# A change to a kernel

A Trainium2 kernel in raw Bass. Each change is traced through the code before it is run; then its result is given, and at the end why.

## The inputs

From the reference program:

~~~python
kernel_name = 'mk_gnn_preln_d2_gnn_r8_4a5d30'
~~~

The reference program's inputs, by name, type and shape:

~~~text
x: float32 [6250, 256]
src: int32 [106250]
dst: int32 [106250]
edge_attr_4: float32 [106250, 4]
edge_attr_8: float32 [106250, 8]
node_vec1: float32 [6250, 1]
L0_gnn_W_sc0: float32 [64, 64]
L0_gnn_W_sc1: float32 [64, 64]
L0_gnn_W_lin1_0: float32 [64, 64]
L0_gnn_W_lin1_1: float32 [64, 64]
L0_gnn_fc_w0: float32 [8, 64]
L0_gnn_fc_w1: float32 [64, 256]
L0_gnn_W_lin2_0: float32 [128, 64]
L0_gnn_W_lin2_1: float32 [128, 64]
L1_gnn_W0: float32 [256, 256]
L1_gnn_al0: float32 [4, 64]
L1_gnn_ar0: float32 [4, 64]
L1_gnn_b0: float32 [256]
L1_gnn_W1: float32 [256, 256]
L1_gnn_al1: float32 [4, 64]
L1_gnn_ar1: float32 [4, 64]
L1_gnn_b1: float32 [256]
~~~

## The kernel

This version passes the check below. Parts that the changes do not touch are left out, as marked.

~~~python
from contextlib import ExitStack
import concourse.bass as bass
from concourse import mybir
F32 = mybir.dt.float32
I32 = mybir.dt.int32
ACT = mybir.ActivationFunctionType
ALU = mybir.AluOpType
AX = mybir.AxisListType
P = 128
N = 6250
E = 106250
D = 256
MUL = 64
HEADS = 4
HF = D // HEADS
NBAS = 8
RN = 64
G = 8
GE = G * P
NG = -(-E // GE)
NTILES = NG * G
EP = NG * GE
NW = 128
NB = 4
TW = NW // NB
PB = 2 * P
NPB = 2 * -(-(N + NW) // (2 * PB))
NC = NPB * PB
NT = NC // P
SPARE = NC - NW
QV = 3
# ... lines 32 to 34 left out
REAL = NPB - 1
MIN_QUADS, MAX_QUADS = -(-NG // 4), -(-(NG + N // TW) // 4)
TR = G * HEADS
LANES = HEADS * (G + 1)
SCRATCH = 9476
ZW = D + 2 * HEADS
# ... lines 41 to 43 left out
INV_M = MUL ** -0.5
C_S = 0.3826834261417389
C_X = 0.9238795042037964
OUT_SCALE = C_X * (2 * MUL) ** -0.5 / 4.0 * RN ** -0.5
# ... lines 48 to 51 left out
def allocate(nc, ctx, io):
    m = Mem()
    m.io = io
# ... lines 55 to 57 left out
    def dram(name, shape, dt=F32):
        return nc.dram_tensor(name, shape, dt, kind="Internal").ap()
    m.h_rows = dram("h_rows", (NC, D))
    m.x_skip = dram("x_skip", (NC, D))
# ... lines 62 to 68 stand in the diff
    m.places = dram("places", (VT, P, PLACES))
    m.nodes = sb("nodes", [P, 5 * NC])
    m.scratch = sb("scratch", [P, SCRATCH])
    m.src = sb("src_sb", [P, NTILES], I32)
    m.dst = sb("dst_sb", [P, NTILES], I32)
    m.sh = sb("sh_sb", [P, NTILES * 4])
# ... lines 75 to 85 left out
    m.fc1 = sb("fc1_sb", [P, 4 * MUL])
    m.lin1 = sb("lin1_sb", [P, 2, 4 * MUL])
    m.lin2 = sb("lin2_sb", [P, 2, MUL])
    m.wz = [sb(f"wz{l}", [P, 2, ZW]) for l in range(2)]
    m.bias = [sb(f"bias{l}", [P, 2]) for l in range(2)]
    m.headsel = sb("headsel", [HEADS, 2, P])
    m.eps = sb("eps", [P, 1])
    m.lane_sel = sb("lane_sel", [LANES, P + HEADS])
    m.fac_mask = sb("fac_mask", [LANES, 3])
    m.perm = sb("perm", [LANES, 2 * LANES])
    m.lane_low = sb("lane_low", [LANES, 1])
    return m
def table_group(m, v):
    return m.tab[0:1, bass.ds(v, 1)]
def table_base(m, v):
    return m.tab[0:1, bass.ds(v + (VT + 1), 1)]
# ... lines 102 to 105 left out
def load_columns(eng, m, v):
    return eng.value_load(m.tab[0:1, bass.ds(v + (2 * VT + 1), 1)], min_val=0, max_val=NW)
def load_block(eng, m, quad):
    return eng.value_load(m.tab[0:1, bass.ds(quad + (3 * VT + 1), 1)], min_val=0, max_val=NPB - 1)
def load_rest(eng, m, last_quad):
    first = eng.value_load(m.tab[0:1, bass.ds(last_quad + (3 * VT + 1 + QT), 1)], min_val=0, max_val=REAL - 1)
    lead = eng.value_load(m.tab[0:1, bass.ds(last_quad + (3 * VT + 1 + 2 * QT), 1)], min_val=1, max_val=MAX_QUADS)
    return first, lead
def load_last_quad(eng, m):
# ... lines 115 to 120 stand in the diff
def rows_of(t, n):
    return t[bass.ds(n * PB, PB), :].rearrange("(t p) d -> p t d", p=P)
def tile(a, w=D):
    return a[:, 0:2 * w].rearrange("p (t d) -> p t d", t=2)
def chunks(a, c=2):
    return a.rearrange("p (c n) -> p c n", c=c)
def front_stage(nc, m):
    io = m.io
    V = nc.vector
    with ExitStack() as ctx:
        def sem(name):
            return m.sems.enter_context(nc.semaphore("fr_" + name))
        def ps(name):
            return ctx.enter_context(nc.psum_tensor("fr_" + name, [P, 512], F32))
        areas = [[m.nodes, 4 * NC, 5 * NC], [m.scratch, 0, SCRATCH]]
# ... lines 136 to 141 left out
        b.x = [part(P, PAIRS) for _ in range(X_SLOTS)]
        b.h = [part(P, PAIRS) for _ in range(2)]
        b.hT = [part(P, 2 * PB) for _ in range(2)]
        b.rows = [part(P, PAIRS) for _ in range(ROW_SLOTS)]
# ... lines 146 to 172 left out
        flags = part(NG, (G + 1) * (P + 1))
        whole = part(NG, 2 * G)
        runs = part(NG, 2 * LANES)
# ... lines 176 to 178 left out
        done_by = part(1, QT + 1)
        att_col = part(P, 8)
        head_of = part(P, 2 * HEADS)
        att_sel = part(P, 8 * HEADS)
# ... lines 183 to 190 stand in the diff
        (s_ends, s_edges, s_dstrows, s_lin1, s_nvec, s_w, s_zero, s_blank, s_ident, s_iota, s_lanes, s_heads, s_sel, s_dve, s_pairs,
         s_first, s_places, s_bc, s_tab, s_tabback, s_flags, s_attT, s_att_wT, s_att, s_att_out) = [
            sem(n) for n in ("ends", "edges", "dstrows", "lin1", "nvec", "weights", "zeroed", "blank", "ident", "iota", "lanes",
                             "heads", "sel", "dve", "pairs", "first", "places", "rows_broadcast", "table_stored", "table_loaded",
# ... lines 195 to 199 left out
        def _(sp):
            def load(n):
                r = n % X_SLOTS
                if n >= X_SLOTS:
                    sp.wait_ge(st_skip[r], 16 * (n // X_SLOTS))
# ... lines 205 to 221 stand in the diff
                sp.dma_start(line[:, GE:GE + 2], rows_at[1][:, 0:2]).then_inc(s_dstrows, 16)
            def table_out():
                sp.wait_ge(s_dve, TABLE_DONE)
                for k in range(3):
# ... lines 226 to 228 left out
                             step[:, 6 * QV:7 * QV]).then_inc(s_tab, 16)
            def table_in():
                sp.wait_ge(s_tab, 4 * 16)
                sp.dma_start(m.tab[:, 0:VT], m.steps_i[0:1, :]).then_inc(s_tabback, 16)
# ... lines 233 to 251 stand in the diff
                elif n == 2:
                    weight(m.fc1[0:RN, :], io["fc_w1"])
                    weight(m.fc1[RN:2 * RN, :], io["fc_w1"])
# ... lines 255 to 275 stand in the diff
                sp.dma_start(pairs_of(m.h_rows, n), b.rows[r]).then_inc(st_rows[r], 16)
                sp.wait_ge(s_skip, 2 * n + 2)
                r = n % X_SLOTS
                sp.dma_start(pairs_of(m.x_skip, n), b.x[r]).then_inc(st_skip[r], 16)
# ... lines 280 to 304 stand in the diff
                nc.gpsimd.iota(iota_i[:, 0:1], [[0, 1]], base=0, channel_multiplier=1)
                nc.gpsimd.iota(m.cols[:], [[1, TW]], base=0, channel_multiplier=0, allow_small_or_imprecise_dtypes=True)
                nc.gpsimd.iota(wide_cols, [[1, NW]], base=0, channel_multiplier=0, allow_small_or_imprecise_dtypes=True)
                nc.gpsimd.iota(gcols, [[1, NG]], base=0, channel_multiplier=0, allow_small_or_imprecise_dtypes=True)
                nc.gpsimd.iota(vcol, [[1, QV]], base=0, channel_multiplier=QV,
                               allow_small_or_imprecise_dtypes=True).then_inc(s_iota, 1)
                nc.gpsimd.memset(runs, LOW)
                nc.gpsimd.memset(flags, 0.0).then_inc(s_iota, 1)
            def lanes():
# ... lines 314 to 322 left out
                fwd, bwd = [m.perm[:, k * LANES:(k + 1) * LANES].rearrange("r (h e) -> r h e", h=HEADS) for k in range(2)]
# ... lines 324 to 328 left out
                EACH = LANES // HEADS
                spread = m.lane_sel[:, 0:P].rearrange("r (a f) -> r a f", a=2)
                half = m.fac_mask[:, 0:2]
                nc.gpsimd.affine_select(out=spread, in_=spread, compare_op=ALU.not_equal, fill=1.0, base=0,
                                        pattern=[[-EACH, 2], [0, HF]], channel_multiplier=1)
                nc.gpsimd.affine_select(out=half, in_=half, compare_op=ALU.is_ge, fill=LOW, base=0,
# ... lines 335 to 338 left out
                nc.gpsimd.affine_select(out=half, in_=half, compare_op=ALU.is_ge, fill=LOW, base=2 * EACH - 1,
# ... lines 340 to 342 left out
            def heads():
                nc.gpsimd.memset(head_of, 0.0).then_inc(s_heads, 1)
                pool.wait_ge(s_heads, 1)
                for half in range(2):
                    for c in range(2):
                        at = c * HEADS + 2 * c + half
                        ins = nc.gpsimd.memset(head_of[half * MUL:half * MUL + MUL, at:at + 1], 1.0)
                    ins.then_inc(s_heads, 1)
                    pool.wait_ge(s_heads, half + 2)
            def attention():
                pool.wait_ge(s_w, 16 * WEIGHTS)
                nc.gpsimd.tensor_tensor(
                    att_sel.rearrange("p (a c h) -> p a c h", a=4, c=2),
                    att_col.rearrange("p (a c o) -> p a c o", a=4, o=1).broadcast_to([P, 4, 2, HEADS]),
# ... lines 357 to 363 stand in the diff
                pool.wait_ge(s_mv, n + 1)
                nc.gpsimd.tensor_scalar(b.nm[r], b.mv[r][:, 0:1], -1.0, None, ALU.mult).then_inc(s_nm, 1)
                if n >= 2:
                    pool.wait_ge(s_pT, n - 1)
                mean = b.mv[r][:, 2:3]
                nc.gpsimd.tensor_scalar(h[:, 0:MUL], x[:, 0:MUL], mean, 0.0, ALU.subtract, ALU.max)
                nc.gpsimd.tensor_scalar(h[:, MUL:D].rearrange("p (c v) -> p c v", c=3),
                                        x[:, MUL:D].rearrange("p (v c) -> p c v", c=3), mean, 0.0,
                                        ALU.subtract, ALU.max).then_inc(s_h_pool, 1)
            nc.gpsimd.memset(m.ident[:], 0.0).then_inc(s_blank, 1)
            pool.wait_ge(s_blank, 1)
# ... lines 375 to 391 stand in the diff
                pe.wait_ge(s_ident, 1)
                pe.wait_ge(s_nvec, 16)
                for t in range(2):
                    for half in range(2):
                        ins = nc.tensor.matmul(ps_rows[half * MUL:half * MUL + MUL, t * NPB:(t + 1) * NPB],
                                               m.ident[:, t::2], m.nvec[:, half:NT:2], start=True, stop=True,
# ... lines 398 to 405 left out
            def att_transposes(l):
                if l == 0:
                    pe.wait_ge(s_w, 16 * WEIGHTS)
                    pe.wait_ge(s_dve, TABLE_DONE)
                    pe.wait_ge(s_places, 1)
                else:
                    pe.wait_ge(s_att_wT, 1)
                for c in range(2):
                    for o in range(2):
                        ins = nc.tensor.transpose(ps_first[:, c * D + o * P:c * D + (o + 1) * P],
                                                  m.wz[l][:, o, c * P:(c + 1) * P], m.ident[:])
                ins.then_inc(s_attT, 1)
            def att_terms(l):
                pe.wait_ge(s_att_wT, l + 1)
                pe.wait_ge(s_sel, 1)
                terms = att_sel.rearrange("p (l k c h) -> p l k c h", l=2, k=2, c=2)
                for o in range(2):
                    for c in range(2):
                        at = (2 * l + o) * 2 * HEADS
                        out = ps_rows[:, at:at + 2 * HEADS].rearrange("p (k h) -> p k h", k=2)
                        ins = nc.tensor.matmul(out, wT[:, c * D + o * P:c * D + (o + 1) * P], terms[:, l, :, c, :],
                                               start=(c == 0), stop=(c == 1), skip_group_check=True)
                ins.then_inc(s_att, 1)
            def transposes(n):
                h = tile(b.h[n % 2])
                for t in range(2):
                    pe.wait_ge(s_h if t == 0 else s_h_pool, n + 1)
                    for c in range(2):
                        ins = nc.tensor.transpose(pT[n % 2][:, c * PB + t * P:c * PB + (t + 1) * P],
                                                  h[:, t, c * P:(c + 1) * P], m.ident[:])
                ins.then_inc(s_pT, 1)
            def products(n):
                u = n % 2
                if n == 0:
                    pe.wait_ge(s_lin1, 8 * 16)
                pe.wait_ge(s_hT, n + 1)
                for t in range(2):
                    if n >= 2:
                        pe.wait_ge(s_rows, 2 * (n - 2) + t + 1)
                    for c in range(2):
                        out = pO[u][t][:, :].rearrange("p (k f) -> p k f", k=2)[:, :, c * P:(c + 1) * P]
                        ins = nc.tensor.matmul(out, b.hT[u][:, c * PB + t * P:c * PB + (t + 1) * P],
# ... lines 448 to 455 stand in the diff
                if n == 2:
# ... lines 457 to 466 stand in the diff
            def done(ins):
                count[0] += 1
                ins.then_inc(s_dve, 1)
                dve.wait_ge(s_dve, count[0])
            def statistics(n):
                u, r = n % 2, n % 4
                dve.wait_ge(x_in[n % X_SLOTS], 16 * (n // X_SLOTS + 1))
                x = tile(b.x[n % X_SLOTS])
# ... lines 475 to 481 left out
            def scales(n):
# ... lines 483 to 487 left out
                V.tensor_tensor(b.rz[r].rearrange("p (k t) -> p k t", k=2), z,
                                b.rs[r].rearrange("p (o t) -> p o t", o=1).broadcast_to([P, 2, 2]), ALU.mult).then_inc(s_rz, 1)
            def skip(n, t):
                dve.wait_ge(s_pO, 2 * n + t + 1)
                dve.wait_ge(s_rz, n + 1)
                sk = tile(b.x[n % X_SLOTS])
                zc = b.rz[n % 4][:, 2 + t:3 + t]
                V.scalar_tensor_tensor(sk[:, t, 0:MUL], pO[n % 2][t][:, D:D + MUL], zc, sk[:, t, 0:MUL], ALU.mult, ALU.add)
                V.scalar_tensor_tensor(
                    sk[:, t, MUL:D].rearrange("p (v c) -> p v c", c=3),
                    pO[n % 2][t][:, D + MUL:2 * D].rearrange("p (c v) -> p v c", c=3), zc,
                    sk[:, t, MUL:D].rearrange("p (v c) -> p v c", c=3), ALU.mult, ALU.add).then_inc(s_skip, 1)
            def pair_scales():
                dve.wait_ge(s_pairs, 1)
                z = m.nvec[:, NT:3 * NT].rearrange("p (n k t) -> p n k t", k=2, t=2)
                here = ps_rows[:, 0:2 * NPB].rearrange("p (t n) -> p n t", t=2)
                V.tensor_scalar(z[:, :, 0, :], here, INV_M, None, ALU.mult)
                done(V.tensor_scalar(z[:, :, 1, :], here, C_S * INV_M, None, ALU.mult))
            def step_counts():
# ... lines 507 to 523 left out
                marks["rows"] = count[0]
# ... lines 525 to 528 left out
            def lane_places():
                dve.wait_ge(s_lanes, 2)
                done(V.tensor_reduce(m.lane_low[:], m.perm[:, 0:LANES:G + 1], AX.X, ALU.add))
# ... lines 532 to 541 left out
            def table():
                dve.wait_ge(s_bc, 1)
                cnt, group, base, width, at, low, neg = [step[:, k * QV:(k + 1) * QV] for k in range(7)]
# ... lines 545 to 549 left out
                done(V.tensor_tensor(h, ps_rows[0:VP, 0:NG].rearrange("v (o g) -> v o g", o=1).broadcast_to(over_q),
                                     vcol.rearrange("v (q o) -> v q o", o=1).broadcast_to(over_q), ALU.is_le))
                done(V.tensor_reduce(cnt, h, AX.X, ALU.add))
                done(V.tensor_scalar(group, cnt, -1.0, None, ALU.add))
                done(V.tensor_tensor(h, gcols.rearrange("v (o g) -> v o g", o=1).broadcast_to(over_q),
                                     group.rearrange("v (q o) -> v q o", o=1).broadcast_to(over_q), ALU.is_equal))
                done(V.tensor_tensor(h2, hit.rearrange("v (o q g) -> v o q g", o=1, q=QV).broadcast_to(over_kq),
                                     ps_rows[0:VP, NG:3 * NG].rearrange("v (k o g) -> v k o g", k=2, o=1).broadcast_to(over_kq),
                                     ALU.mult))
                done(V.tensor_reduce(both, h2, AX.X, ALU.add))
                done(V.tensor_tensor(at, vcol, width, ALU.mult))
                done(V.tensor_tensor(at, at, base, ALU.add))
                done(V.tensor_scalar(low, at, float(SPARE), None, ALU.min))
# ... lines 563 to 567 left out
            def edge_flags():
                dve.wait_ge(s_dstrows, 32)
                dve.wait_ge(s_iota, 2)
                at = flags[:, 0:G * (P + 1)].rearrange("g (k j) -> g k j", k=G)
                V.tensor_tensor(at[:, :, 0:P], line[:, 0:GE].rearrange("g (k j) -> g k j", k=G),
                                line[:, 1:GE + 1].rearrange("g (k j) -> g k j", k=G), ALU.not_equal)
                V.tensor_tensor(at[:, :, P], line[:, P:GE + 1:P], line[:, P + 1:GE + 2:P], ALU.not_equal)
                V.tensor_tensor(whole[:, 0:G], line[:, 0:GE:P], line[:, P:GE + 1:P], ALU.not_equal)
                done(V.tensor_tensor(whole[:, G:2 * G], line[:, 1:GE + 1:P], line[:, P + 1:GE + 2:P], ALU.not_equal))
                V.tensor_scalar(flags, flags, LOW, None, ALU.mult)
                run = runs.rearrange("g (d h e) -> g d h e", d=2, h=HEADS)
                V.tensor_scalar(run[:, 0, :, 1:G + 1],
                                whole[:, 0:G].rearrange("g (o k) -> g o k", o=1).broadcast_to([NG, HEADS, G]),
                                LOW, None, ALU.mult)
                done(V.tensor_scalar(run[:, 1, :, 0:G - 1],
                                     whole[:, G + 1:2 * G].rearrange("g (o k) -> g o k", o=1).broadcast_to([NG, HEADS, G - 1]),
                                     LOW, None, ALU.mult))
                marks["flags"] = count[0]
            def second_weights():
                dve.wait_ge(s_w, 16 * WEIGHTS)
                done(V.tensor_scalar(m.lin2[:], m.lin2[:], OUT_SCALE, None, ALU.mult))
                V.tensor_scalar(m.lin2[0:MUL, 0, :], m.lin2[0:MUL, 0, :], INV_SQRT3, None, ALU.mult)
            def block_places():
                dve.wait_ge(s_tabback, 64)
                block_of, first, lead = [m.tab[:, 3 * VT + 1 + k * QT:3 * VT + 1 + (k + 1) * QT] for k in range(3)]
                done(V.tensor_scalar(final_i, m.tab[:, VT + 1:2 * VT + 1:4], PB.bit_length() - 1, None, ALU.arith_shift_right))
# ... lines 594 to 601 left out
                done(V.scalar_tensor_tensor(final, done_by[:, 1:QT + 1], -float(NPB), final, ALU.add, ALU.mult))
                done(V.tensor_scalar(block_of, final, float(REAL), None, ALU.add))
            V.memset(m.lin1[:], 0.0)
            V.memset(m.fc0[:], 0.0).then_inc(s_zero, 1)
            V.memset(m.eps[:], EPS)
# ... lines 607 to 618 stand in the diff
                    skip(n - 3, 1)
                if n == 2:
                    step_counts()
                elif n == 3:
                    node_places()
                elif n == 4:
                    table()
                elif n == 5:
# ... lines 627 to 640 stand in the diff
                var = b.mv[r].rearrange("p (t k) -> p t k", k=2)[:, :, 1]
                nc.scalar.activation(b.sd[r], var, ACT.Sqrt, bias=m.eps[:, 0:1]).then_inc(s_sd, 1)
            def hidden(n):
                x, h = tile(b.x[n % X_SLOTS])[:, 0, :], tile(b.h[n % 2])[:, 0, :]
                act.wait_ge(s_nm, n + 1)
                if n >= 2:
                    act.wait_ge(s_pT, n - 1)
                nc.scalar.activation(h[:, 0:MUL], x[:, 0:MUL], ACT.Relu, bias=b.nm[n % 4])
                nc.scalar.activation(h[:, MUL:D].rearrange("p (c v) -> p c v", c=3),
                                     x[:, MUL:D].rearrange("p (v c) -> p c v", c=3), ACT.Relu, bias=b.nm[n % 4]).then_inc(s_h, 1)
# ... lines 651 to 655 left out
            def rows(n, t):
                r = n % ROW_SLOTS
                act.wait_ge(s_skip, 2 * n + t + 1)
                if t == 0 and n >= ROW_SLOTS:
                    act.wait_ge(st_rows[r], 16 * (n // ROW_SLOTS))
                zs = b.rz[n % 4][:, t:t + 1]
                nc.scalar.activation(tile(b.rows[r])[:, t, :], pO[n % 2][t][:, 0:D], ACT.Copy, scale=zs).then_inc(s_rows, 1)
            def edge_places():
                act.wait_ge(s_first, 1)
                nc.scalar.copy(m.first[:, :, 0:NB], ps_first[:, 0:NB * NG].rearrange("p (g j) -> p g j", j=NB))
                for j in range(NB):
                    at = slice(j * TW, (j + 1) * TW)
                    ins = nc.scalar.copy(m.first[at, :, NB], ps_first[at, j:NB * NG:NB])
                ins.then_inc(s_places, 1)
            def att_columns(l):
                act.wait_ge(s_attT, l + 1)
                if l == 1:
                    act.wait_ge(s_att, 1)
                nc.scalar.copy(wT, ps_first[:, :]).then_inc(s_att_wT, 1)
            def att_weights(l):
                act.wait_ge(s_att, l + 1)
# ... lines 677 to 697 stand in the diff
FLAGS_DONE = TABLE_DONE + 2
def all_steps(eng, last_quad, step):
    with eng.Fori(0, last_quad) as quad:
        for r in range(4):
# ... lines 702 to 705 left out
def stage_sources(nc, act, m, v, idx, idx_ready):
    g = load_group(act, m, v)
    nc.scalar.copy(idx, m.src[:, bass.ds(g * G, G)]).then_inc(idx_ready, 1)
    return g
def stage_places(nc, act, m, v, g, staged, columns, staged_ready):
    first = load_columns(act, m, v)
    minus_base = m.minus_base[:, bass.ds(v, 1)]
    nc.scalar.activation(staged[:, 0:G], m.dst[:, bass.ds(g * G, G)], ACT.Identity, bias=minus_base)
    nc.scalar.activation(staged[:, G:STAGED], m.first[:, bass.ds(g, 1), :].rearrange("p o k -> p (o k)"), ACT.Relu,
                         bias=minus_base)
    nc.scalar.copy(columns, m.pick_cols[:, bass.ds(first, NW)]).then_inc(staged_ready, 1)
# ... lines 717 to 719 left out
def places_row(m, v):
    return m.places[bass.ds(v, 1), :, :].rearrange("o p w -> (o p) w")
def one_hot(hot, k):
    at = ((k % 2) * NB + k // 2) * TW
    return hot[:, at:at + TW]
def conv_stage(nc, m):
    V = nc.vector
    UNIT = 4
    BLOCKS = 8
    with ExitStack() as ctx:
        def sem(name):
            return m.sems.enter_context(nc.semaphore("ce_" + name))
# ... lines 732 to 737 left out
        def nodes_part(width, slots):
            a = [m.nodes[:, free_nodes[0] + u * width:free_nodes[0] + (u + 1) * width] for u in range(slots)]
# ... lines 740 to 746 left out
        msg = nodes_part(UNIT * BLOCKS * MUL, 2)
        sums = nodes_part(BLOCKS * MUL, 1)[0]
        rec = [nodes_part(PLACES, 1)[0], m.lin1[:, :, :].rearrange("p c n -> p (c n)")]
# ... lines 750 to 756 left out
        node.y = nodes_part(4 * PB, 1)[0]
        node.h = node.y[:, 0:2 * D]
        node.x = nodes_part(2 * D, 1)[0]
        node.hT = part(2 * PB, slots=1)[0]
        node.rows = part(2 * ZW, slots=1)[0]
        node.zero = part(1, slots=1)[0]
        node.stat, node.mv, node.sd, node.rs, node.nm = [part(w, slots=1)[0] for w in (12, 4, 2, 2, 2)]
        ps_w = [ctx.enter_context(nc.psum_tensor(f"ce_w{q}", [P, UNIT, 4, MUL], F32)) for q in range(2)]
# ... lines 765 to 771 left out
        second.x, second.hT, second.rows = xg[0][:, 0:2 * D], xg[1][:, 0:2 * PB], xg[2][:, 0:2 * ZW]
# ... lines 773 to 777 left out
        ea8_in = sem("ea8_in")
        st_places = [sem(f"st_places{u}") for u in range(2)]
        x_in, y_in, s_pX, s_x1, s_bn, s_mv, s_sd, s_rs, s_nm, s_h, s_pT, s_hT, s_pZ, s_rows, st_x1, st_hT, st_rows, dve_go = [
            sem("node_" + n) for n in ("x_in", "y", "pX", "x1", "bn", "mv", "sd", "rs", "nm", "h", "pT", "hT", "pZ", "rows",
                                       "st_x1", "st_hT", "st_rows", "dve_go")]
        node_cols = chunks(m.nodes[:, 0:4 * NC], 4)
        got = [sem(f"gathered{u}") for u in range(4)]
        (sp_done, idx_ready, staged_ready, harmonics_ready, pool_go, hid_ps, hid_ready, w_ready, msg_ready, rel_ready, hot_ready,
         hots_ready, pick_ready, unit_summed, sums_ready, summed, added) = [
            sem(n) for n in ("sp_done", "idx_ready", "staged_ready", "harmonics_ready", "pool_go", "hid_ps", "hid_ready", "w_ready",
# ... lines 788 to 791 left out
        def _(sp):
            last_quad = load_last_quad(sp, m)
            def load(v):
                g = load_group(sp, m, v)
                sp.dma_start(ea8, m.io["ea8_t"][bass.ds(g * 2 * NBAS, 2 * NBAS), :]).then_inc(ea8_in, 16)
# ... lines 797 to 799 left out
            def load_x(n, k):
                sp.wait_ge(s_h, k + 1)
                sp.wait_ge(st_x1, k * 16 + 16)
                sp.dma_start(tile(node.x), rows_of(m.x_skip, n)).then_inc(x_in, 16)
            def load_second_x(n, k):
                sp.wait_ge(y_in, k)
                sp.dma_start(tile(second.x), rows_of(m.x_skip, n)).then_inc(x_in, 16)
# ... lines 807 to 809 left out
            def store_hT(n, k, b=node):
                sp.wait_ge(s_hT, k + 1)
                sp.dma_start(m.hT[0][bass.ds(n, 1), :, :].rearrange("o p n -> (o p) n"), b.hT).then_inc(st_hT, 16)
            def store_rows(n, k, b=node):
                sp.wait_ge(s_rows, k * 2 + 4)
                sp.dma_start(rows_of(m.z_rows[0], n), tile(b.rows, ZW)).then_inc(st_rows, 16)
# ... lines 816 to 852 left out
        def _(act):
# ... lines 854 to 863 left out
            def deviation_of(k, b=node):
                act.wait_ge(s_mv, k + 1)
                var = b.mv.rearrange("p (t k) -> p t k", k=2)[:, :, 1]
                nc.scalar.activation(b.sd, var, ACT.Sqrt, bias=m.eps[:, 0:1]).then_inc(s_sd, 1)
            def hidden_state(k, b=node):
                act.wait_ge(s_nm, k + 1)
                for t in range(2):
                    ins = nc.scalar.activation(tile(b.h)[:, t, :], tile(b.x)[:, t, :], ACT.Relu,
                                               bias=b.nm[:, t:t + 1], scale=b.rs[:, t:t + 1])
# ... lines 873 to 878 left out
            def rows(k, t):
                act.wait_ge(s_pZ, k * 2 + (t + 1))
                if t == 0:
                    act.wait_ge(st_rows, k * 16 + 16)
                nc.scalar.copy(node.rows[:, t * ZW:(t + 1) * ZW], ps_node[:, 0:ZW]).then_inc(s_rows, 1)
            def last_rows(k, t, b):
                act.wait_ge(s_pZ, k * 2 + (t + 1))
                if t == 0 and b is node:
                    act.wait_ge(st_rows, k * 16 + 16)
                nc.scalar.copy(b.rows[:, t * ZW:(t + 1) * ZW], b.tables[t][:, 0:ZW]).then_inc(s_rows, 1)
# ... lines 889 to 924 left out
        def _(pool):
            last_quad = load_last_quad(pool, m)
            def step(quad, r, ahead):
                v = quad * 4 + r
                pool.wait_ge(idx_ready, v + 1).then_inc(pool_go, 1)
                for q in range(2):
                    u = (2 * r + q) % 4
                    pool.wait_ge(msg_ready, v * 2 + (q + 1)).then_inc(pool_go, 1)
                    for i in range(UNIT):
                        k = 2 * i + q
                        nc.gpsimd.indirect_dma_start(
                            xg[u][:, i * D:(i + 1) * D], None, m.h_rows,
                            bass.IndirectOffsetOnAxis(ap=idx[r][:, k:k + 1], axis=0)).then_inc(got[u], 16)
            all_steps(pool, last_quad, step)
        @block.tensor
        def _(pe):
            last_quad = load_last_quad(pe, m)
            def hidden(v):
                pe.wait_ge(ea8_in, v * 16 + 16)
                nc.tensor.matmul(ps_hid[:, :], m.fc0[:, :], ea8, start=True, stop=True).then_inc(hid_ps, 1)
            def weights(v, u, q):
# ... lines 946 to 948 left out
                for a in range(2):
                    for half in range(2):
                        rows = slice(half * RN, half * RN + RN)
# ... lines 952 to 955 left out
            def tile_sums(v, u, q):
# ... lines 957 to 960 left out
                for c in range(4):
                    for j in range(NB):
                        blocks = msg[q][:, j * BLOCKS * MUL:(j + 1) * BLOCKS * MUL].rearrange("p (b f) -> p b f", b=BLOCKS)
                        out = ps_part[j * TW:(j + 1) * TW, :].rearrange("p (b f) -> p b f", b=BLOCKS)
                        at = ((q * NB + j) * 4 + c) * TW
                        if c == 0:
                            here, these = out[:, 1:BLOCKS:2, :], blocks[:, 0:4, :]
                        else:
                            here, these = out[:, 0:2 * c + 1:2 * c, :], blocks[:, 3 + c:8:4 - c, :]
# ... lines 970 to 1052 left out
        def _(dve):
# ... lines 1054 to 1103 left out
            def take_sums(n, k, windows, b=node):
# ... lines 1105 to 1107 left out
                at = node_cols[:, :, bass.ds(n * PB, PB)]
                V.tensor_copy(chunks(b.y, 4), at).then_inc(y_in, 1)
            def clear_sums(n, k):
                at = node_cols[:, :, bass.ds(n * PB, PB)]
                dve.wait_ge(y_in, k + 1).then_inc(dve_go, 1)
                V.tensor_copy(at[:, 0:3, :], node.zero.rearrange("p (c o) -> p c o", c=1).broadcast_to([P, 3, PB]))
            def state(n, k, loaded, b=node):
                x = tile(b.x)
                dve.wait_ge(x_in, loaded)
# ... lines 1117 to 1182 left out
def gat_stage(nc, m, layer):
    V = nc.vector
    with ExitStack() as ctx:
        def sem(name):
            return m.sems.enter_context(nc.semaphore(f"ge{layer}_" + name))
# ... lines 1188 to 1210 left out
        seg = [scratch(P + 1, LANES) for u in range(2)]
        run = [scratch(2 * LANES, 1) for u in range(2)]
        state = scratch(2 * LANES, 1)
        ends = scratch(2 * P, LANES)
        start_at = scratch(1, LANES)
        top = scratch(P, LANES)
        raw = scratch(TR)
        score = [scratch(LANES) for u in range(2)]
        diff = [scratch(LANES) for u in range(2)]
        node = Mem()
        node.x, node.h, node.hT, node.skip = [part(2 * PB) for _ in range(4)]
        node.rows = part(2 * ZW)
        node.den = part(PB, HEADS)
        node.zero = part(1)
        fd = [sb(f"fd{u}", [LANES, 1]) for u in range(2)]
        fac = [sb(f"fac{u}", [LANES, 3]) for u in range(2)]
        ps_eT = ps("eT", [LANES, 512])
# ... lines 1228 to 1230 left out
        ps_runs = ps("runs", [P, 512])
# ... lines 1232 to 1234 left out
        second.x, second.h, second.hT, second.skip = [zg[0][:, i * 2 * PB:(i + 1) * 2 * PB] for i in range(4)]
        second.rows = zg[1][:, 0:2 * ZW]
        second.den = zg[1][0:HEADS, 2 * ZW:2 * ZW + PB]
# ... lines 1238 to 1241 left out
        lv = ps_runs[0:1, 0:2 * LANES]
        ini = ps_runs[0:LANES, 128:130]
        ps_max = ps_runs[:, 256:256 + LANES]
# ... lines 1245 to 1247 left out
        (x_in, skip_in, s_max, s_den, s_pR, s_t, s_v, s_neg, s_ex, s_em, s_hT, s_pT, s_pZ, s_rows, st_hT, st_rows) = [
            sem("node_" + n) for n in ("x_in", "skip_in", "max", "den", "pR", "t", "v", "neg", "ex", "em", "hT", "pT", "pZ",
                                       "rows", "st_hT", "st_rows")]
        ROWS = 2 if layer == 0 else 1
        er_in = [sem(f"er_in{r}") for r in range(4)]
        rec_in = [sem(f"places_in{r}") for r in range(4)]
        seg_in = [sem(f"seg_in{u}") for u in range(2)]
        got = [sem(f"gathered{r}") for r in range(4)]
        (sp_done, pe_go, idx_ready, pool_go, hotT_ps, hotT_ready, er4_ps, er4_ready,
         er_ready, raw_ready, score_ready, eT_ready, ends_ready, lv_ready, state_ready, ini_ready, init_ready, fwd_ready,
         max_ready, maxT_ready, diff_ready, ex_ready, rows_scaled, rows_act_ready, half_summed, part_summed, sums_ready, scaled,
         summed, added) = [
            sem(n) for n in ("sp_done", "pe_go", "idx_ready", "pool_go", "hotT_ps", "hotT_ready", "er4_ps", "er4_ready", "er_ready", "raw_ready", "score_ready",
# ... lines 1261 to 1268 left out
        def head_rows(r, k, h):
            at = k * ZW + h * HF
            return zg[r][:, at:at + HF]
        @block.sync
        def _(sp):
            last_quad = load_last_quad(sp, m)
            def load_er(v, r):
                base = load_base(sp, m, v)
                sp.dma_start(erw[r], m.z_rows[layer][bass.ds(base, NW), D + HEADS:ZW]).then_inc(er_in[r], 16)
            def load_places(v, r):
# ... lines 1279 to 1285 stand in the diff
                sp.dma_start(node.x, m.hT[layer][bass.ds(n, 1), :, :].rearrange("o p n -> (o p) n")).then_inc(x_in, 16)
            def load_skip(n, k):
                sp.wait_ge(s_rows, k + 1)
                sp.dma_start(tile(node.skip), rows_of(m.x1_rows, n)).then_inc(skip_in, 16)
            def load_second(n, k):
                sp.wait_ge(s_den, k)
                sp.dma_start(second.x, m.hT[layer][bass.ds(n, 1), :, :].rearrange("o p n -> (o p) n")).then_inc(x_in, 16)
                if layer == 1:
                    sp.dma_start(tile(second.skip), rows_of(m.x1_rows, n)).then_inc(skip_in, 16)
            def store_hT(n, k, b=node):
                sp.wait_ge(s_hT, k + 2)
                sp.dma_start(m.hT[1][bass.ds(n, 1), :, :].rearrange("o p n -> (o p) n"), b.hT).then_inc(st_hT, 16)
            def store_rows(n, k, b=node):
                sp.wait_ge(s_rows, k * ROWS + 2 * ROWS)
                if layer == 0:
                    sp.dma_start(rows_of(m.z_rows[1], n), tile(b.rows, ZW)).then_inc(st_rows, 16)
                else:
                    sp.dma_start(rows_of(m.io["out"], n), tile(b.rows)).then_inc(st_rows, 16)
# ... lines 1304 to 1333 left out
            sp.sem_inc(st_rows, 16)
# ... lines 1335 to 1339 left out
            for u in range(2):
                sp.wait_ge(seg_in[u], last_quad * 64 + 64).then_inc(sp_done, 1)
            with sp.Fori(first, REAL, 2) as n:
# ... lines 1343 to 1350 left out
                for st in (st_hT, st_rows) if layer == 0 else (st_rows,):
                    sp.wait_ge(st, k * 16 + 48).then_inc(sp_done, 1)
        @block.scalar
        def _(act):
# ... lines 1355 to 1358 left out
            def exponential(k, b=node):
# ... lines 1360 to 1364 left out
                nc.scalar.activation(b.ps[:, :], b.h, ACT.Copy, bias=-1.0).then_inc(s_em, 1)
            def rows(k, t):
                act.wait_ge(s_pZ, k * 2 + (t + 1))
                if t == 0:
                    act.wait_ge(st_rows, k * 16 + 16)
                nc.scalar.copy(node.rows[:, t * ZW:(t + 1) * ZW], ps_node[:, 0:ZW]).then_inc(s_rows, 1)
            def last_rows(k, t, b):
                act.wait_ge(s_pZ, k * 2 + (t + 1))
                if t == 0 and b is node:
                    act.wait_ge(st_rows, k * 16 + 16)
                nc.scalar.copy(b.rows[:, t * ZW:(t + 1) * ZW], b.tables[t][:, 0:ZW]).then_inc(s_rows, 1)
# ... lines 1376 to 1379 left out
            def exponentials(v, r, u):
# ... lines 1381 to 1383 left out
                nc.scalar.activation(fac[u][:, :], m.fac_mask[:, :], ACT.Exp, bias=fd[u][:, 0:1]).then_inc(ex_ready, 1)
            exponentials(0, 0, 0)
            def step(quad, r, ahead):
# ... lines 1387 to 1393 left out
                for k in range(1, G, 2):
                    for h in range(HEADS):
                        at = k * ZW + D + h
# ... lines 1397 to 1420 left out
        def _(pool):
            last_quad = load_last_quad(pool, m)
            def step(quad, r, ahead):
                v = quad * 4 + r
                pool.wait_ge(idx_ready, v + 1).then_inc(pool_go, 1)
                for q, released in ((0, half_summed), (1, part_summed)):
                    pool.wait_ge(released, v + 1).then_inc(pool_go, 1)
                    for k in range(q, G, 2):
                        nc.gpsimd.indirect_dma_start(
                            zg[r][:, k * ZW:(k + 1) * ZW], None, m.z_rows[layer],
                            bass.IndirectOffsetOnAxis(ap=idx[r][:, k:k + 1], axis=0)).then_inc(got[r], 16)
# ... lines 1432 to 1434 left out
        def _(pe):
# ... lines 1436 to 1456 left out
            def line_up(v):
                pe.wait_ge(ends_ready, v + 1).then_inc(pe_go, 1)
                for k in range(2):
                    at = slice(k * LANES, (k + 1) * LANES)
# ... lines 1461 to 1469 left out
            def transpose_max(v):
                pe.wait_ge(max_ready, v + 1).then_inc(pe_go, 1)
                nc.tensor.transpose(ps_max, top, m.ident[0:LANES, 0:LANES]).then_inc(maxT_ready, 1)
# ... lines 1473 to 1586 left out
        def _(dve):
# ... lines 1588 to 1607 left out
            def within_tiles(v, u, loaded):
                dve.wait_ge(eT_ready, v + 1)
                dve.wait_ge(seg_in[u], loaded)
# ... lines 1611 to 1613 left out
            def over_tiles(v, u):
                dve.wait_ge(lv_ready, v + 1)
                V.tensor_tensor_scan(state[:, 0:LANES], run[u][:, 0:LANES], lv[:, 0:LANES], LOW, ALU.add, ALU.max)
                V.tensor_tensor_scan(state[:, 2 * LANES - 1:LANES - 1:-1], run[u][:, 2 * LANES - 1:LANES - 1:-1],
                                     lv[:, 2 * LANES - 1:LANES - 1:-1], LOW, ALU.add, ALU.max).then_inc(state_ready, 1)
            def into_tiles(v, u):
# ... lines 1620 to 1622 left out
                V.tensor_tensor_scan(ahead_max, seg[u][:, 0:P], eT, ends[:, P - 1:P], ALU.add, ALU.max).then_inc(fwd_ready, 1)
# ... lines 1624 to 1634 left out
            def scale_rows(r, first, last):
                rows = zg[r].rearrange("p (k w) -> p k w", w=ZW)[:, first:last:2, 0:D].rearrange("p k (h f) -> p k h f", h=HEADS)
# ... lines 1637 to 1655 left out
            def denominators(n, k, windows, b=node):
# ... lines 1657 to 1659 left out
                V.tensor_scalar(b.den, den[:, bass.ds(n * PB, PB)], 1e-30, None, ALU.max).then_inc(s_max, 1)
                dve.wait_ge(s_max, k + 1)
                V.reciprocal(b.den, b.den).then_inc(s_den, 1)
            def node_state(n, k, loaded, b=node):
                x, t = chunks(b.x), chunks(b.ps[:, :])
                dve.wait_ge(x_in, loaded)
                dve.wait_ge(s_pR, k + 2)
                V.tensor_tensor(t, cols[:, :, bass.ds(n * PB, PB)], t, ALU.mult).then_inc(s_t, 1)
# ... lines 1668 to 1681 left out
            def output(k, loaded, b=node):
                dve.wait_ge(s_pT, k + 1)
                dve.wait_ge(skip_in, loaded)
                if b is node:
                    dve.wait_ge(st_rows, k * 16 + 16)
                V.tensor_tensor(b.rows[:, 0:2 * D], b.ps[:, :], b.skip, ALU.add).then_inc(s_rows, 1)
# ... lines 1688 to 1776 left out
def kernel(**inputs):
# ... lines 1778 to 1781 left out
    def padded(rows, n, fill=0):
# ... lines 1783 to 1785 left out
    dst = padded(a["dst"], EP, N)
# ... lines 1787 to 1807 left out
    io = {k: nc.dram_tensor(k, v.shape, mybir.dt.from_np(v.dtype), kind="ExternalInput").ap() for k, v in arrays.items()}
    io["out"] = nc.dram_tensor("out", (NC, D), F32, kind="ExternalOutput").ap()
# ... lines 1810 to 1812 left out
~~~

## The check

Each version is built for the chip and then run in the instruction-level simulator with its race detector on. The run must end, and the outputs must be finite and agree with the reference within bounds. A version can fail by a data race, a semaphore race, a deadlock, NaN or inf, wrong values, a read of memory that it has not written, or a refusal by the build. The simulator fills memory that was never written with NaN and refuses most reads of bytes that still belong to an earlier tile.

## Change 1, to the kernel above

~~~diff
--- before.py
+++ after.py
@@ -62,7 +62,7 @@
     m.x1_rows = dram("x1_rows", (NC, D))
     m.hT = [dram(f"hT{l}", (NPB, P, 2 * PB)) for l in range(2)]
     m.z_rows = [dram(f"z_rows{l}", (NC, ZW)) for l in range(2)]
-    m.tile_flags = dram("tile_flags", (NG * LANES, P + 1))
+    m.tile_flags = dram("tile_flags", (NG, G + 1, P + 1))
     m.run_flags = dram("run_flags", (NG, 2 * LANES))
     m.steps_i = dram("steps_i", (3, VT), I32)
     m.steps_f = dram("steps_f", (1, VT))
@@ -115,6 +115,9 @@
     return eng.value_load(m.nsteps[0:1, 1:2], min_val=MIN_QUADS - 1, max_val=MAX_QUADS - 1)
 PAIRS = 2 * D
 X_SLOTS = 8
+X_SEMS = X_SLOTS
+AHEAD = 6
+BLOCKS = NPB - 1
 ROW_SLOTS = 3
 def pairs_of(t, n):
     return t[n * PB:(n + 1) * PB, :].rearrange("(p t) d -> p (t d)", t=2)
@@ -183,8 +186,9 @@
         ps_rows, ps_first = ps("rows"), ps("first")
         pT = [ps(f"pT{u}") for u in range(2)]
         pO = [[ps(f"pO{u}{t}") for t in range(2)] for u in range(2)]
-        x_in = [sem(f"x_in{r}") for r in range(X_SLOTS)]
-        st_skip = [sem(f"st_skip{r}") for r in range(X_SLOTS)]
+        x_in = [sem(f"x_in{r}") for r in range(X_SEMS)]
+        st_skip = [sem(f"st_skip{r}") for r in range(X_SEMS)]
+        st_blank = sem("st_blank")
         st_rows = [sem(f"st_rows{r}") for r in range(ROW_SLOTS)]
         (s_bn, s_mv, s_sd, s_rs, s_nm, s_rz, s_h, s_h_pool, s_pT, s_hT, s_pO, s_rows, s_skip) = [
             sem(n) for n in ("bn", "mv", "sd", "rs", "nm", "rz", "h", "h_pool", "pT", "hT", "pO", "rows", "skip")]
@@ -205,17 +209,6 @@
                 sp.dma_start(b.x[r], pairs_of(io["x"], n)).then_inc(x_in[r], 16)
             def weight(dst, src):
                 sp.dma_start(dst, src).then_inc(s_w, 16)
-            def first_layer():
-                sp.wait_ge(s_zero, 1)
-                for c in range(2):
-                    for half in range(2):
-                        rows = slice(half * MUL, half * MUL + MUL)
-                        at = half * MUL
-                        scalar_part = c == 0 and half == 0
-                        sp.dma_start(m.lin1[rows, c, at:at + MUL],
-                                     io["W_lin1_0" if scalar_part else "W_lin1_1"]).then_inc(s_lin1, 16)
-                        sp.dma_start(m.lin1[rows, c, 2 * MUL + at:2 * MUL + at + MUL],
-                                     io["W_sc0" if scalar_part else "W_sc1"]).then_inc(s_lin1, 16)
             def line_rows():
                 rows_at = [io["dst_line"][k * GE:(NG + k) * GE].rearrange("(g j) -> g j", j=GE) for k in range(2)]
                 sp.dma_start(line[:, 0:GE], rows_at[0]).then_inc(s_dstrows, 16)
@@ -233,19 +226,19 @@
                 sp.dma_start(m.tab[:, VT + 1:2 * VT + 1], m.steps_i[1:2, :]).then_inc(s_tabback, 16)
                 sp.dma_start(m.tab[:, 2 * VT + 1:3 * VT + 1], m.steps_i[2:3, :]).then_inc(s_tabback, 16)
                 sp.dma_start(m.minus_base[:, :], m.steps_f[0, :].partition_broadcast(P)).then_inc(s_tabback, 16)
-            def flags_out(h):
+            def flags_out():
                 sp.wait_ge(s_dve, FLAGS_DONE)
-                by_head = m.tile_flags.rearrange("(g h e) j -> h g (e j)", h=HEADS, e=G + 1)
-                sp.dma_start(by_head[h], flags).then_inc(s_flags, 16)
-                if h == 0:
-                    sp.dma_start(m.run_flags, runs).then_inc(s_flags, 16)
+                sp.dma_start(m.tile_flags.rearrange("g e j -> g (e j)"), flags).then_inc(s_flags, 16)
+                sp.dma_start(m.run_flags, runs).then_inc(s_flags, 16)
+            def attention_columns(l, name, k):
+                for c in range(2):
+                    here = slice(c * P, c * P + P)
+                    at = 4 * l + 2 * k + c
+                    weight(att_col[:, at:at + 1], io[f"{name}{l}"][here].rearrange("(p o) -> p o", o=1))
             def between(n):
                 lo, hi = slice(0, MUL), slice(MUL, 2 * MUL)
                 if n == 0:
                     line_rows()
-                    sp.dma_start(m.src[:, :], io["src_t"]).then_inc(s_edges, 16)
-                    sp.dma_start(m.dst[:, :], io["dst_t"]).then_inc(s_edges, 16)
-                    sp.dma_start(m.sh[:, :], io["sh_t"]).then_inc(s_edges, 16)
                 elif n == 1:
                     weight(m.fc0[0:NBAS, 0:RN], io["fc_w0"])
                     weight(m.fc0[NBAS:2 * NBAS, RN:2 * RN], io["fc_w0"])
@@ -255,21 +248,34 @@
                 elif n == 3:
                     weight(m.lin2[lo, 0, :], io["W_lin2_0"][hi, :])
                     weight(m.lin2[hi, 0, :], io["W_lin2_0"][lo, :])
+                elif n == 4:
                     weight(m.lin2[:, 1, :], io["W_lin2_1"])
-                elif n in (4, 5):
-                    l = n - 4
+                    weight(m.bias[0][:, :], io["b0_t"])
+                elif n in (5, 6):
+                    l = n - 5
                     weight(m.wz[l][:, :, 0:D], io[f"W{l}"].rearrange("(c p) n -> p c n", p=P))
-                    weight(m.bias[l][:, :], io[f"b{l}_t"])
-                    for c in range(2):
-                        here = slice(c * P, c * P + P)
-                        weight(att_col[:, 4 * l + c:4 * l + c + 1], io[f"al{l}"][here].rearrange("(p o) -> p o", o=1))
-                        weight(att_col[:, 4 * l + 2 + c:4 * l + 3 + c], io[f"ar{l}"][here].rearrange("(p o) -> p o", o=1))
                 elif n == 7:
                     table_out()
+                elif n in (8, 9):
+                    attention_columns(n - 8, "al", 0)
                 elif n == 10:
                     table_in()
-                elif n in range(14, 14 + HEADS):
-                    flags_out(n - 14)
+                elif n in (11, 12):
+                    attention_columns(n - 11, "ar", 1)
+                elif n == 13:
+                    weight(m.bias[1][:, :], io["b1_t"])
+                elif n == 14:
+                    flags_out()
+                elif n == 18:
+                    sp.dma_start(m.src[:, :], io["src_t"]).then_inc(s_edges, 16)
+                elif n == 19:
+                    sp.dma_start(m.dst[:, :], io["dst_t"]).then_inc(s_edges, 16)
+                elif n == 17:
+                    sp.wait_ge(s_blank, 2)
+                    for rows in (m.h_rows, m.x_skip):
+                        sp.dma_start(pairs_of(rows, BLOCKS), m.nodes[:, 0:PAIRS]).then_inc(st_blank, 16)
+                elif n == 20:
+                    sp.dma_start(m.sh[:, :], io["sh_t"]).then_inc(s_edges, 16)
             def store(n):
                 sp.wait_ge(s_rows, 2 * n + 2)
                 r = n % ROW_SLOTS
@@ -280,25 +286,26 @@
             load(0)
             load(1)
             sp.dma_start(m.nvec[:, 0:NT], io["nvec_t"]).then_inc(s_nvec, 16)
+            load(2)
+            load(3)
             sp.dma_start(ends, io["dst_ends"]).then_inc(s_ends, 16)
             sp.dma_start(first_i, io["dst_t"][0:1, :]).then_inc(s_ends, 16)
             sp.dma_start(last_i, io["dst_t"][P - 1:P, :]).then_inc(s_ends, 16)
-            load(2)
-            first_layer()
-            for n in range(3, X_SLOTS):
+            for n in range(4, X_SLOTS):
                 load(n)
-            for n in range(NPB):
+            for n in range(BLOCKS):
+                if X_SLOTS <= n + AHEAD < BLOCKS:
+                    load(n + AHEAD)
                 between(n)
                 store(n)
-                if X_SLOTS <= n + 6 < NPB:
-                    load(n + 6)
             sp.wait_ge(s_tabback, 64)
-            sp.wait_ge(s_flags, 16 * (HEADS + 1))
+            sp.wait_ge(s_flags, 32)
             sp.wait_ge(s_edges, 48)
+            sp.wait_ge(st_blank, 32)
             for r in range(ROW_SLOTS):
-                sp.wait_ge(st_rows[r], 16 * len(range(r, NPB, ROW_SLOTS)))
-            for r in range(X_SLOTS):
-                sp.wait_ge(st_skip[r], 16 * len(range(r, NPB, X_SLOTS)))
+                sp.wait_ge(st_rows[r], 16 * len(range(r, BLOCKS, ROW_SLOTS)))
+            for r in range(X_SEMS):
+                sp.wait_ge(st_skip[r], 16 * len(range(r, BLOCKS, X_SEMS)))
         @block.gpsimd
         def _(pool):
             def counters():
@@ -357,7 +364,9 @@
                     head_of.rearrange("p (o c h) -> p o c h", o=1, c=2).broadcast_to([P, 4, 2, HEADS]),
                     ALU.mult).then_inc(s_sel, 1)
             def zero(n):
-                nc.gpsimd.memset(m.nodes[:, n * 4 * PB:(n + 1) * 4 * PB], 0.0)
+                ins = nc.gpsimd.memset(m.nodes[:, n * 4 * PB:(n + 1) * 4 * PB], 0.0)
+                if n == 0:
+                    ins.then_inc(s_blank, 1)
             def hidden(n):
                 u, r = n % 2, n % 4
                 x, h = tile(b.x[n % X_SLOTS])[:, 1, :], tile(b.h[u])[:, 1, :]
@@ -375,17 +384,17 @@
             nc.gpsimd.affine_select(out=m.ident[:], in_=m.ident[:], compare_op=ALU.not_equal, fill=1.0, base=0,
                                     pattern=[[-1, P]], channel_multiplier=1).then_inc(s_ident, 1)
             counters()
-            for n in range(NPB + 0):
-                if n < NPB:
-                    hidden(n)
+            for n in range(BLOCKS):
+                hidden(n)
                 if n == 1:
                     lanes()
                 elif n == 2:
                     heads()
-                elif n == 12:
+                elif n == 17:
                     attention()
-                if n < NPB:
-                    zero(n)
+                zero(n)
+            for n in range(BLOCKS, NPB):
+                zero(n)
         @block.tensor
         def _(pe):
             def pair_scales():
@@ -448,8 +457,8 @@
                                                m.lin1[:, c, :], start=(c == 0), stop=True, skip_group_check=True)
                     ins.then_inc(s_pO, 1)
             pair_scales()
-            for n in range(1, NPB + 2):
-                if n - 1 < NPB:
+            for n in range(1, BLOCKS + 2):
+                if n - 1 < BLOCKS:
                     transposes(n - 1)
                 if n >= 2:
                     products(n - 2)
@@ -457,10 +466,10 @@
                     first_places()
                 elif n == 3:
                     table_rows()
-                elif n in (13, 15):
-                    att_transposes((n - 13) // 2)
-                elif n in (14, 16):
-                    att_terms((n - 14) // 2)
+                elif n in (18, 20):
+                    att_transposes((n - 18) // 2)
+                elif n in (19, 21):
+                    att_terms((n - 19) // 2)
         @block.vector
         def _(dve):
             count = [0]
@@ -607,12 +616,12 @@
             V.memset(m.tab[:, VT:VT + 1], SPARE)
             V.memset(ones_lhs, 1.0)
             done(V.memset(ones_row, 1.0))
-            for n in range(NPB + 3):
-                if n < NPB:
+            for n in range(BLOCKS + 3):
+                if n < BLOCKS:
                     statistics(n)
                 if n == 1:
                     pair_scales()
-                if 1 <= n <= NPB:
+                if 1 <= n <= BLOCKS:
                     scales(n - 1)
                 if n >= 3:
                     skip(n - 3, 0)
@@ -627,14 +636,25 @@
                     edge_flags()
                 elif n == 8:
                     lane_places()
-                elif n == 14:
-                    second_weights()
                 elif n == 16:
                     block_places()
+                elif n == 18:
+                    second_weights()
             assert (marks["first"], marks["rows"], marks["table"], marks["flags"]) == (
                 FIRST_DONE, ROWS_DONE, TABLE_DONE, FLAGS_DONE), marks
         @block.scalar
         def _(act):
+            def first_layer():
+                act.wait_ge(s_zero, 1)
+                for c in range(2):
+                    for half in range(2):
+                        rows = slice(half * MUL, half * MUL + MUL)
+                        at = half * MUL
+                        scalar_part = c == 0 and half == 0
+                        nc.scalar.dma_start(m.lin1[rows, c, at:at + MUL],
+                                     io["W_lin1_0" if scalar_part else "W_lin1_1"]).then_inc(s_lin1, 16)
+                        nc.scalar.dma_start(m.lin1[rows, c, 2 * MUL + at:2 * MUL + at + MUL],
+                                     io["W_sc0" if scalar_part else "W_sc1"]).then_inc(s_lin1, 16)
             def deviation(n):
                 r = n % 4
                 act.wait_ge(s_mv, n + 1)
@@ -677,21 +697,22 @@
                 at = 2 * l * 2 * HEADS
                 nc.scalar.copy(m.wz[l][:, :, D:ZW],
                                ps_rows[:, at:at + 4 * HEADS].rearrange("p (c j) -> p c j", c=2)).then_inc(s_att_out, 1)
-            for n in range(NPB + 3):
-                if n < NPB:
+            first_layer()
+            for n in range(BLOCKS + 3):
+                if n < BLOCKS:
                     deviation(n)
                     hidden(n)
-                if 1 <= n <= NPB:
+                if 1 <= n <= BLOCKS:
                     copy_hT(n - 1)
                 if n >= 3:
                     rows(n - 3, 0)
                     rows(n - 3, 1)
                 if n == 4:
                     edge_places()
-                elif n in (14, 16):
-                    att_columns((n - 14) // 2)
-                elif n in (15, 17):
-                    att_weights((n - 15) // 2)
+                elif n in (19, 21):
+                    att_columns((n - 19) // 2)
+                elif n in (20, 22):
+                    att_weights((n - 20) // 2)
 FIRST_DONE = 3
 ROWS_DONE = FIRST_DONE + 11
 TABLE_DONE = ROWS_DONE + 3 + 3 + 10
@@ -1279,7 +1300,8 @@
                 sp.dma_start(rec[r], places_row(m, v)).then_inc(rec_in[r], 16)
             def load_seg(v, u):
                 g = load_group(sp, m, v)
-                sp.dma_start(seg[u], m.tile_flags[bass.ds(g * LANES, LANES), :]).then_inc(seg_in[u], 16)
+                by_head = m.tile_flags[bass.ds(g, 1), :, :].broadcast_to([HEADS, G + 1, P + 1])
+                sp.dma_start(seg[u], by_head).then_inc(seg_in[u], 16)
                 sp.dma_start(run[u], m.run_flags[bass.ds(g, 1), :]).then_inc(seg_in[u], 16)
             def load_x(n, k):
                 sp.wait_ge(s_hT, k + 1)
~~~

### Trace

1. The hunks, in order.
 - `tile_flags` becomes (NG, G+1, P+1).
 - `X_SEMS`, `AHEAD = 6` and `BLOCKS = NPB - 1` are new.
 - `st_blank` is new; `x_in` and `st_skip` are sized by `X_SEMS`.
 - `first_layer` leaves SP.
 - `flags_out` makes two DMAs; `between` is redistributed (weights, edges, a blank store).
 - SP loads are reordered, block loops run to `BLOCKS`, and end waits change.
 - Pool `zero(0)` increments `s_blank`; `attention` moves to trip 17.
 - PE attention moves to 18..21.
 - DVE `second_weights` moves to 18.
 - ACT gains `first_layer`; its attention work moves to 19..22.
 - `load_seg` reads a broadcast view.

2. Constants. NPB = 2*ceil(6378/512) = 26, NC = 6656, BLOCKS = 25, NG = 104, LANES = 36. Twenty-five blocks hold 6400 rows, above N = 6250. `conv_stage` has its own local `BLOCKS = 8`; it shadows the module name only there. The name is safe.

3. Who writes rows 6400..6655 of `h_rows` and `x_skip`, now that block 25 is skipped? At n = 17, `pairs_of(rows, BLOCKS)` is stored from `m.nodes[:, 0:PAIRS]`, 512 columns. `zero(0)` clears columns 0..1023, so every byte is written. The front stage's own areas in `m.nodes` start at 4*NC. `s_blank` gets 1 from the `m.ident` memset, Pool waits for it, and `zero(0)` makes 2. `sp.wait_ge(s_blank, 2)` therefore means `zero(0)` completed. The last `zero` calls cover blocks 25 and up to column 26*1024 = 4*NC. `st_blank` reaches 32 by two DMAs and only the full 32 is awaited. Rows past N carry zeros, finite data.

4. Slots. SP loads 0..7 first. At n = 2, `load(8)` waits `st_skip[0]` ≥ 16, from `store(0)`, already issued at trip 0. At n = 10, `load(16)` waits 32 on slot 0, from block 8's store at trip 8. At n = 18, `load(24)` waits 48, from block 16. Each needs block n-2 only, so placing the load before `store(n)` makes no cycle. End waits count `range(r, 25, 8)` and `range(r, 25, 3)`, matching the stores.

5. Does the removed SP wait on `s_zero` leave the `fc0` DMAs racing `V.memset(m.fc0[:], 0.0)`? The weights go out at n = 1, after `store(0)`. That waits `s_rows` ≥ 2; ACT `rows(0, t)` waits `s_skip`; DVE `skip` waits `s_pO`; PE `products(0)` waits `s_lin1` ≥ 128; those DMAs follow `act.wait_ge(s_zero, 1)`, whose increment is on the `fc0` memset itself. The chain closes it. At n = 0 only `line_rows` runs, which writes `line`, untouched by those memsets.

6. `first_layer` on ACT: eight DMAs give 128, the value PE awaits. ACT waits only for early DVE memsets, so nothing circular. The Trainium skill's DMA page has ACT issuing DMAs by hardware generation; these are plain copies, legal there.

7. `s_w` count. Old: 2 + 2 + 3 + 2*6 = 19. New: n = 1: 2; n = 2: 2; n = 3: 2; n = 4: 2; n = 5, 6: 2; n = 8, 9: 4; n = 11, 12: 4; n = 13: 1. Total 19, so `16 * WEIGHTS` still fits. Column `4*l + 2*k + c` gives `al` at 4l+c and `ar` at 4l+2+c, as before.

8. Can the late weights deadlock? The last goes out at SP trip 13, after `store(12)`, which needs DVE and ACT trip 15 and PE trip 14. Pool blocks on `s_w` at 17, after `hidden(17)`; PE and DVE at 18. All lie later. `block_places` at 16 waits `s_tabback` 64 from SP trip 10, which needs `table` at DVE trip 4.

9. Attention order. PE 18 signals `s_attT` 1. ACT 19 does `copy_hT(18)`, needing PE 19's `transposes(18)`, which precedes `att_terms(0)`. Then `att_columns(0)` gives `s_att_wT` 1, releasing PE 19. `att_weights(0)` at ACT 20 follows `s_att` 1. PE 20 overwrites `ps_first` after `s_att_wT` 1. ACT 21 needs `transposes(20)`, issued at PE 21 before `att_terms(1)`, and the products of PE 20. PE 21's `att_terms(1)` waits `s_att_wT` 2.

10. Could `att_terms(1)` write `ps_rows` while `att_weights(0)` reads that bank? `s_att_wT` 2 is incremented at ACT 21, after ACT 20's copy; the Trainium skill's PSUM page calls the ScalarE queue strict FIFO. Closed. ACT trips reach 27, so 22 is reached.

11. Tails. DVE, ACT trips 0..27 reach `skip(24)` and `rows(24)`; PE to 26 reaches `products(24)`; Pool `hidden(24)`. Totals agree. `second_weights` adds a `done` after every marked count, so the asserts hold.

12. Edges. `src`, `dst`, `sh` load at 18, 19, 20, each 16, and SP awaits 48 before the stage ends. The printed readers are in the conv stage; left-out lines might read earlier, but none printed does.

13. Flags. `flags` is [104, 1161]; "g e j -> g (e j)" is [104, 1161]. `s_flags` totals 32 as awaited. In `load_seg` the source is [4, 9, 129] with step 0 on heads, the destination [36, 129]: 4644 elements each, order h*9+e on both, the old row order. Is a repeated source a fault? The Trainium skill's DMA page allows a source to repeat and only warns of fewer engines (4 here). Semaphore totals on `seg_in` stay two DMAs. Rank differs (3 against 2); whether the builder requires equal shapes is not printed, and the destination keeps partitions in dim 0.

14. Forecast: no ordering, count or coverage fault appears. The riskiest new access is the broadcast `load_seg`, closed by equal counts and row order; the residual risk is a build refusal over its rank. A pass is expected.

Verdict before the run: it passes the check (chance of passing: 80 in 100).

### Result

The version passed the check.

## Why change 1 passed

A near version was refused by the build:

~~~text
AssertionError: Cannot rearrange SBTensorHandle or PSumTensorHandle across different partitions
  line 1796, in build: gat_stage(nc, m, layer)
  line 1291, in gat_stage: @block.sync
  line 1329, in _: load_seg(u, u)
  line 1302, in load_seg: sp.dma_start(seg[u].rearrange("(h e) j -> h e j", h=HEADS), by_head).then_inc(seg_in[u], 16)
~~~

From that version to this one:

~~~diff
--- before.py
+++ after.py
@@ -271,4 +271,8 @@
                 elif n == 19:
                     sp.dma_start(m.dst[:, :], io["dst_t"]).then_inc(s_edges, 16)
+                elif n == 17:
+                    sp.wait_ge(s_blank, 2)
+                    for rows in (m.h_rows, m.x_skip):
+                        sp.dma_start(pairs_of(rows, BLOCKS), m.nodes[:, 0:PAIRS]).then_inc(st_blank, 16)
                 elif n == 20:
                     sp.dma_start(m.sh[:, :], io["sh_t"]).then_inc(s_edges, 16)
@@ -295,10 +299,8 @@
                 between(n)
                 store(n)
-            sp.wait_ge(s_blank, 2)
-            sp.dma_start(pairs_of(m.x_skip, BLOCKS), m.nodes[:, 0:PAIRS]).then_inc(st_blank, 16)
             sp.wait_ge(s_tabback, 64)
             sp.wait_ge(s_flags, 32)
             sp.wait_ge(s_edges, 48)
-            sp.wait_ge(st_blank, 16)
+            sp.wait_ge(st_blank, 32)
             for r in range(ROW_SLOTS):
                 sp.wait_ge(st_rows[r], 16 * len(range(r, BLOCKS, ROW_SLOTS)))
@@ -1300,5 +1302,5 @@
                 g = load_group(sp, m, v)
                 by_head = m.tile_flags[bass.ds(g, 1), :, :].broadcast_to([HEADS, G + 1, P + 1])
-                sp.dma_start(seg[u].rearrange("(h e) j -> h e j", h=HEADS), by_head).then_inc(seg_in[u], 16)
+                sp.dma_start(seg[u], by_head).then_inc(seg_in[u], 16)
                 sp.dma_start(run[u], m.run_flags[bass.ds(g, 1), :]).then_inc(seg_in[u], 16)
             def load_x(n, k):
~~~

The riskiest line is the new load of `seg[u]`. `tile_flags` now keeps one copy per group, so `load_seg` must spread 9 rows over 4 heads into 36 partitions. The source `by_head` is [4, 9, 129] with the heads repeated; the destination is [36, 129]. Both hold 4644 elements, and row h*9+e is the same on each side.

What keeps it right is `sp.dma_start(seg[u], by_head)`: the SBUF side keeps its 36 partitions in dim 0, and only the DRAM side has three dims. The near version split the partitions with `seg[u].rearrange("(h e) j -> h e j", h=HEADS)`, and the build stopped there: "Cannot rearrange SBTensorHandle or PSumTensorHandle across different partitions".

The deciding rule is that message. The message does not say why; the Trainium skill's DMA page gives the likely reason: the partition comes from dim 0 only. It adds that an SBUF view whose later dim steps whole partitions builds, runs and mis-addresses; here this builder refused it earlier, so the two differ on when it shows. That the differing ranks are accepted is shown by the pass. The same page allows a source to repeat.

The skipped block 25 is covered by the stores under `elif n == 17:`, after `sp.wait_ge(s_blank, 2)`, and by `sp.wait_ge(st_blank, 32)`. The near version stored only `x_skip`, but its build stopped first, so that effect was not run.

On a chip. No chip run of this version is shown, and a pass in the simulator leaves that open.

The trace in hindsight. The forecast was right. Step 13 decided it: equal element counts, the same row order and "the destination keeps partitions in dim 0". It left open whether ranks 3 and 2 may differ; the pass settles that they may. Recounted: 19 weight DMAs before and after, 25 blocks, 4644 elements, `st_blank` 32, last trips 27 on ACT and 26 on PE.

One clause is false, though no verdict rests on it: step 12 puts the printed readers of the edge arrays in the conv stage. The printed reads of `m.src` and `m.dst` stand in the helpers `stage_sources` and `stage_places`, outside any stage and with no caller printed, and no read of `m.sh` is printed.

Step 3's "Rows past N carry zeros" holds by the printed lines for rows 6400 to 6655; for 6250 to 6399 it rests on the padding of `x`, which is left out. Step 12 rests partly on left-out readers of the edge arrays, and step 7 on the unprinted value of `WEIGHTS`.

To carry over. When a DMA is changed to repeat a DRAM block over groups of partitions, check that the extra dims sit on the DRAM view and that the SBUF tile keeps its partitions unsplit in dim 0, then compare element counts and row order.
